# A change to a kernel

A Trainium2 kernel in raw Bass. Each change is traced through the code before it is run; then its result is given, and at the end why.

## The inputs

From the reference program:

~~~python
kernel_name = 'mk_conv_seq_d2_conv_nhwc768_r4_cd877f'
~~~

The reference program's inputs, by name, type and shape:

~~~text
x: float32 [8, 16, 16, 192]
L0_conv_qkv_w: float32 [192, 576]
L0_conv_qkv_b: float32 [576]
L0_conv_proj_w: float32 [192, 192]
L0_conv_proj_b: float32 [192]
L0_conv_rel_pos_h: float32 [27, 16]
L0_conv_rel_pos_w: float32 [27, 16]
L0_conv_norm1_w: float32 [192]
L0_conv_norm1_b: float32 [192]
L0_conv_norm2_w: float32 [192]
L0_conv_norm2_b: float32 [192]
L0_conv_fc1_w: float32 [192, 768]
L0_conv_fc1_b: float32 [768]
L0_conv_fc2_w: float32 [768, 192]
L0_conv_fc2_b: float32 [192]
L1_conv_wq: float32 [192, 576]
L1_conv_bq: float32 [576]
L1_conv_wk: float32 [192, 576]
L1_conv_bk: float32 [576]
L1_conv_wv: float32 [192, 576]
L1_conv_bv: float32 [576]
L1_conv_rel_pos_0: float32 [31, 48]
L1_conv_rel_pos_1: float32 [31, 48]
L1_conv_wo: float32 [576, 192]
L1_conv_bo: float32 [192]
L1_conv_ln1_scale: float32 [192]
L1_conv_ln1_offset: float32 [192]
L1_conv_ln2_scale: float32 [192]
L1_conv_ln2_offset: float32 [192]
L1_conv_w1: float32 [192, 768]
L1_conv_b1: float32 [768]
L1_conv_w2: float32 [768, 192]
L1_conv_b2: float32 [192]
~~~

## The kernel

This version passes the check below. Parts that the changes do not touch are left out, as marked.

~~~python
from contextlib import ExitStack
import numpy as np
import concourse.bass as bass
from concourse import mybir
F32 = mybir.dt.float32
F32R = mybir.dt.float32r
ALU = mybir.AluOpType
ACT = mybir.ActivationFunctionType
AX = mybir.AxisListType
P = 128
B, H, W, C = 8, 16, 16, 192
T = H * W
NT = T // P
CH = C // 2
# ... lines 15 to 18 left out
HEADS = 12
WS = 14
D0 = C // HEADS
D1 = 48
GH0 = CH // D0
NPAIR = HEADS // 2
N0 = WS * WS
# ... lines 26 to 29 left out
HALF = P // 2
K0ROWS = D0 + 2 * WS
# ... lines 32 to 35 left out
L0_UNITS = [("main", 4 * q + j) if s == 0 else ("rem", 2 * q + j)
            for q in range(3) for s, j in ((0, 0), (0, 1), (1, 0), (0, 2), (0, 3), (1, 1))]
class Img:
    def __init__(self, pair, par):
        self.pair, self.par = pair, par
# ... lines 41 to 45 left out
    def index0(self):
        return isinstance(self.pair, int) and self.pair == 0 and self.par == 0
# ... lines 48 to 57 left out
    for pair in range(1, B // 2 - 1):
# ... lines 59 to 67 left out
    for pair in range(1, B // 2 - 1):
# ... lines 69 to 72 left out
def build(nc, a, out):
    with ExitStack() as ctx:
# ... lines 75 to 81 left out
        def sem(name):
            return ctx.enter_context(nc.semaphore(name))
        bank = [ctx.enter_context(nc.psum_tensor(f"bank{i}", [P, 512], F32)) for i in range(8)]
        S_BANK, PT_BANK, O_BANK, G_BANK = bank[0:3], bank[3:5], bank[5], bank[6:8]
        Y_BANK = O_BANK
        x_all = sb("x_all", [P, B * NT, C])
        x_view = a["x"].rearrange("b (t r) w c -> (r w) (b t) c", t=NT)
# ... lines 89 to 117 left out
        kpad0 = sb("kpad0", [HALF + D0, NPAIR])
# ... lines 119 to 123 left out
        obias = [sb(f"obias{l}", [P, C]) for l in range(2)]
        fc2b = [sb(f"fc2b{l}", [P, C]) for l in range(2)]
        flip = sb("flip", [31, 31])
        flip27 = sb("flip27", [27, 27])
        reltab = [sb("reltab_h0", [CH, 27]), sb("reltab_w0", [CH, 27]),
                  sb("reltab_h1", [CH, 31]), sb("reltab_w1", [CH, 31])]
        blk0 = sb("blk0", [CH, GH0])
        blk1 = sb("blk1", [CH, 2])
        relw = [carve(CH, "relw_h0", WS, GH0, WS), carve(CH, "relw_w0", WS, GH0, WS)] + relw1
# ... lines 133 to 142 left out
        def transpose_halves(t):
            cols = slice(t * P, (t + 1) * P)
            return (G_BANK[0][:, cols], xhat[:, t, 0:P]), (G_BANK[1][:, cols], xhat[:, t, P:2 * P])
        def low_parts(done):
            nc.vector.tensor_tensor(xnL[:, 0, :], xnT[:, 0, :], xnH[:, 0, :].bitcast(F32), ALU.subtract).then_inc(done, 1)
            nc.vector.scalar_tensor_tensor(xnL[:, 1, :], xnH[:, 1, :].bitcast(F32), low_rows[:, 0:1], xnT[:, 1, :],
                                           ALU.mult, ALU.add).then_inc(done, 1)
# ... lines 150 to 154 left out
        xhat = sb("xhat", [P, NT, 2 * P])
# ... lines 156 to 160 left out
        QK = [sb(f"QK_{i}", [P, 2 * HEADS, T]) for i in range(2)]
        Q1 = [qk[0:K1ROWS, 0:HEADS, :] for qk in QK]
        K1 = [qk[0:K1ROWS, HEADS:2 * HEADS, :] for qk in QK]
        Q0 = [qk[:, 0:NPAIR, :] for qk in QK]
        K0 = [qk[:, NPAIR:HEADS, :] for qk in QK]
        dense = sb("dense", [CH, 2 * NPAIR, T])
# ... lines 167 to 169 left out
        KP0 = carve(P, "KP0", NPAIR, N0)
        k_const, q_const = sb("k_const", [HALF, T]), sb("q_const", [HALF, T])
        xr0 = sb("xr0", [CH, 2, NREM])
        xm0 = rel_dense[0:CH].rearrange("p g t -> p (g t)")[:, 0:2 * N0].rearrange("p (c t) -> p c t", c=2)
# ... lines 174 to 176 left out
        PTm0 = area[0:HT0, 0:HEADS * 2 * N0].rearrange("p (h k q) -> p h k q", h=HEADS, k=2)
# ... lines 178 to 181 left out
        PTr0 = area[0:NREM, HEADS * 2 * N0:HEADS * 2 * N0 + NPAIR * P].rearrange("p (h q) -> p h q", h=NPAIR)
        AO0 = area[:, HEADS * 2 * N0 + NPAIR * P:HEADS * 2 * N0 + NPAIR * P + 3 * T].rearrange("p (q t) -> p q t", q=3)
        relnat = []
        for i, (n, rep, d) in enumerate(((27, GH0, D0), (27, GH0, D0), (31, 2, D1), (31, 2, D1))):
            relnat.append(area[0:n, (16 + i) * P:(16 + i) * P + rep * d].rearrange("r (h d) -> r h d", d=d))
        nmax = sb("nmax", [P, 3, 2])
        esum = sb("esum", [P, 3, 2])
# ... lines 189 to 202 stand in the diff
        low_rows_set = sem("low_rows_set")
# ... lines 204 to 209 stand in the diff
        prep_dve = sem("prep_dve")
        prep_pool = sem("prep_pool")
        relw_h0_done = sem("relw_h0_done")
        relw_w0_done = sem("relw_w0_done")
# ... lines 214 to 219 stand in the diff
        xdone = [sem(f"xdone{i}") for i in range(4)]
        def col(v, n, off=0, p=CH):
            return v[off:off + p * n].rearrange("(c p) -> p c", p=p)
        def bcast(v, n=P):
            return v.partition_broadcast(n)
        def norm_loads(i, w_, b_):
            return [(lnw[i][:], col(a[w_], 2)), (lnb[i][:], col(a[b_], 2))]
        def chunks(dst, src):
            return [(dst[:, 0], src[0:P]), (dst[0:CB, 1], src[P:C]), (dst[CB:P, 1], src[P:C])]
        def norm_chunks(i, w_, b_):
            return chunks(lnw[i], a[w_]) + chunks(lnb[i], a[b_])
        def table_loads(i, name):
            r_, rep, d = relnat[i].shape
            return [(relnat[i], a[name].unsqueeze(1).broadcast_to([r_, rep, d]))]
        qkvb = a["L0_conv_qkv_b"]
        for_norm = [(ident[:], a["c_ident"])] + norm_loads(0, "L0_conv_norm1_w", "L0_conv_norm1_b")
        first = [(wqkv0[:], a["L0_conv_qkv_w"].rearrange("(c p) n -> p c n", p=CH)),
                 (flip27[:], a["c_flip27"]), (blk0[:], a["c_blk0"])]
        first += table_loads(0, "L0_conv_rel_pos_h") + table_loads(1, "L0_conv_rel_pos_w")
# ... lines 239 to 247 stand in the diff
                 (fc1b[0][:], col(a["L0_conv_fc1_b"], NM, p=P)), (fc1b[1][:], col(a["L1_conv_b1"], NM, p=P)),
                 (fc2b[0][:], bcast(a["L0_conv_fc2_b"])), (fc2b[1][:], bcast(a["L1_conv_b2"]))]
        chunked = chunks(fc1w[0], a["L0_conv_fc1_w"]) + norm_chunks(1, "L0_conv_norm2_w", "L0_conv_norm2_b")
# ... lines 251 to 255 left out
        for j in range(4):
            late.append((wproj0[32 * j:32 * j + D0, :, :],
                         a["L0_conv_proj_w"].rearrange("(q j d) n -> j d q n", j=4, d=D0)[j]))
            late.append((vb0[32 * j:32 * j + D0, :], qkvb[2 * C:].rearrange("(q j d) -> j d q", j=4, d=D0)[j]))
# ... lines 260 to 263 left out
        def per_head(v, heads=HEADS):
            return v.unsqueeze(1).broadcast_to([v.shape[0], heads, v.shape[1]])
        def at_remainder(tile, table, first):
            e, v = EDGE * WS, tile[K0ROWS:KR0ROWS, :].rearrange("p (r c) -> p r c", c=W)
            for lo, hi, r, c in ((0, e, slice(0, WS), slice(WS, W)), (e, 2 * e, slice(WS, H), slice(0, WS)),
# ... lines 269 to 276 stand in the diff
            eng.sem_inc(landed[name], 1)
        class Norm:
            def __init__(self, l, x_before):
# ... lines 280 to 283 left out
                self.xhat = sem(f"ln_xhat{l}")
# ... lines 285 to 293 left out
            def x(self, n, t):
                return x_all[:, bass.ds(n.at(NT, t), 1), :].rearrange("p a c -> p (a c)")
# ... lines 296 to 301 left out
            def dve_xhat(self, eng, n, transposed, per, k):
# ... lines 303 to 305 left out
                for t in range(NT):
                    if self.l == 0:
                        parts = ((xhat[:, t, 0:C], self.x(n, t)),)
                    else:
                        parts = ((xhat[:, t, 0:P], self.x(n, t)[:, 0:P]),
                                 (xhat[:, t, P:].rearrange("p (a c) -> p a c", a=2),
                                  self.x(n, t)[:, P:].unsqueeze(1).broadcast_to([P, 2, CB])))
                    for dst, src in parts:
                        norm = nc.vector.tensor_scalar(dst, src, lnag[:, t, 0:1], lnrs[:, t:t + 1],
                                                       ALU.subtract, ALU.mult)
                    norm.then_inc(self.xhat, 1)
        class Mlp:
            def __init__(self, l, func, x_sem, done, last):
                self.l, self.func, self.done, self.last = l, func, done, last
                self.norm = Norm(2 * l + 1, lambda n: (x_sem, n.at(1, 1)))
# ... lines 321 to 330 left out
            def act_weights(self, eng):
                whole, high, _ = fc1s[self.l]
                for half in (slice(0, MLP // 2), slice(MLP // 2, MLP)):
                    nc.scalar.copy(high[:, :, half], whole[:, :, half]).then_inc(self.whi, 1)
# ... lines 335 to 340 left out
            def pe_norm(self, eng, n):
                for c in range(2):
                    if n.counts(2, 0):
                        eng.wait_ge(self.xn[c], n.at(2, 0))
                    for t in range(NT):
                        eng.wait_ge(self.norm.xhat, n.at(NT, t + 1))
# ... lines 347 to 356 left out
            def dve_norm(self, eng, n):
# ... lines 358 to 360 left out
                for dst in (xnT, xnH):
                    nc.vector.tensor_scalar(dst[:, 1, :], G_BANK[1][:, 0:T], lnw[2 * self.l + 1][:, 1:2],
                                            lnb[2 * self.l + 1][:, 1:2], ALU.mult, ALU.add).then_inc(self.xn[1], 1)
# ... lines 364 to 409 left out
            def start(self, eng, which, attention, part):
                if which == "pe":
                    for b in range(2):
                        eng.wait_ge(attention.g_out[b], B * attention.G_OUTS[b])
                    self.pe_norm(eng, Img(0, 0))
                    return
                if part == "stats":
                    self.norm.dve_stats(eng, Img(0, 0))
                    return
                for b in range(2):
                    eng.wait_ge(attention.g_rdy[b], B * attention.G_USES[b])
                if which == "act":
                    self.act_norm(eng, Img(0, 0))
                elif part == "xhat":
                    self.norm.dve_xhat(eng, Img(0, 0), self.xt[1], 1, 0)
                else:
                    self.dve_norm(eng, Img(0, 0))
            def run(self, eng, which, between=None, following=None):
# ... lines 428 to 488 left out
        class Attention:
# ... lines 490 to 536 left out
            def dve_norm(self, eng, n, u):
# ... lines 538 to 542 left out
                for t in range(k):
                    nc.vector.tensor_scalar(Pb[u % 3][0:rows, t, 0:keep], Pb[u % 3][0:rows, t, 0:keep],
                                            rsum[0:rows, u % 3, t:t + 1], None, ALU.mult).then_inc(self.p_rdy, 1)
# ... lines 546 to 554 left out
            def pt_out(self, eng, n, u, copy):
# ... lines 556 to 559 left out
                copy(*self.pt_views(u)).then_inc(self.pt[self.pt_engine(u)], 1)
# ... lines 561 to 563 left out
            def pe_transpose_x(self, eng, n):
                for c in range(2):
                    self.g_free(eng, n, c, 0)
                    for t in range(NT):
                        eng.wait_ge(self.norm.xhat, n.at(NT, t + 1))
                        mm = nc.tensor.transpose(G_BANK[c][0:CH, t * P:(t + 1) * P],
                                                 xhat[:, t, c * CH:(c + 1) * CH], ident[:])
                    mm.then_inc(self.g_rdy[c], 1)
            def act_xn(self, eng, n):
# ... lines 573 to 576 left out
                nc.scalar.activation(xnT[0:CH, 0, :], G_BANK[0][0:CH, 0:T], ACT.Identity,
                                     scale=lnw[2 * self.l][:, 0:1], bias=lnb[2 * self.l][:, 0:1]).then_inc(self.g_out[0], 1)
            def dve_xn(self, eng, n):
# ... lines 580 to 583 left out
                nc.vector.tensor_scalar(xnT[0:CH, 1, :], G_BANK[1][0:CH, 0:T], lnw[2 * self.l][:, 1:2],
                                        lnb[2 * self.l][:, 1:2], ALU.mult, ALU.add).then_inc(self.g_out[1], 1)
# ... lines 586 to 588 left out
            def dve_stats(self, eng, n):
                self.norm.dve_stats(eng, n)
            def dve_xhat(self, eng, n):
                self.norm.dve_xhat(eng, n, self.g_rdy[1], self.G_USES[1], 1 - self.G_USES[1])
            def pool_xbias(self, eng, n):
                s, v = self.norm.x_before(n)
# ... lines 595 to 597 left out
                if isinstance(n.pair, int) and n.pair == 0:
                    eng.wait_ge(obias_done, 2)
                nc.gpsimd.tensor_tensor(xbias[:], x_all[:, bass.ds(n.at(NT, 0), NT), :],
                                        obias[self.l][:].unsqueeze(1).broadcast_to([P, NT, C]),
                                        ALU.add).then_inc(self.xb, 1)
            def dve_back(self, eng, n):
                eng.wait_ge(self.y, n.at(1, 1))
                eng.wait_ge(self.xb, n.at(1, 1))
# ... lines 606 to 612 stand in the diff
                    if started and k <= 2:
                        continue
                    if before_v and k == self.V_SLOT:
                        before_v(eng)
                    for f in fronts[k]:
# ... lines 618 to 635 stand in the diff
                            return n, u + k
                        return (n.next(), u + k - self.NU) if has_next else None
                    for u in range(self.NU):
                        slot(eng, n, u, has_prev, ahead)
                        if not has_next:
                            for part in {"pe": {5: ("transpose",)}, "act": {6: ("xn",)},
                                         "dve": {3: ("stats",), 4: ("xhat",), 6: ("xn",)}}[which].get(u, ()):
                                following(eng, part)
                        if has_next:
                            for f in fronts.get(u, ()):
                                if f not in (self.pe_transpose_x, self.dve_xhat, self.act_xn):
                                    f(eng, n.next())
                    if not has_next:
                        last = len(self.pv_after) - 1
                        if which == "pe":
                            self.pe_values(eng, n, last)
                            self.pe_back(eng, n)
                        elif which == "act":
# ... lines 654 to 658 left out
            def groups_at(self, n, u, has_prev):
                behind = u - self.VALUES_BEHIND
                if behind < 0:
                    return [(n.prev(), g) for g in self.pv_after.get(self.NU + behind, ())] if has_prev else []
                return [(n, g) for g in self.pv_after.get(behind, ())]
# ... lines 664 to 673 left out
            def act_slot(self, eng, n, u, has_prev, ahead):
                if ahead(u, 2):
                    self.act_exp(eng, *ahead(u, 2))
                if self.pt_engine(u) == 0:
                    self.pt_out(eng, n, u, nc.scalar.copy)
# ... lines 679 to 713 left out
        class Attention0(Attention):
# ... lines 715 to 815 left out
            def dve_ao(self, eng, n, q):
# ... lines 817 to 820 left out
                nc.vector.tensor_copy(self.ao_view(q)[:, 0:WS, 0:WS],
                                      O_BANK[:, 0:N0].rearrange("p (r c) -> p r c", c=WS)).then_inc(self.ao[1], 1)
# ... lines 823 to 843 left out
            def dve_xn(self, eng, n):
# ... lines 845 to 848 left out
                nc.vector.tensor_scalar(*self.xn_views(1), lnw[0][:, 1:2], lnb[0][:, 1:2],
                                        ALU.mult, ALU.add).then_inc(self.xmain[1], 1)
# ... lines 851 to 859 left out
            def act_q(self, eng, n, g):
# ... lines 861 to 867 left out
                nc.scalar.activation(self.qd[:, g, :], G_BANK[0][0:CH, 0:T], ACT.Identity,
                                     bias=qb0[:, g:g + 1]).then_inc(self.g_out[0], 1)
            def dve_k(self, eng, n, g):
# ... lines 871 to 875 left out
                nc.vector.tensor_scalar(self.kd[:, g, :], G_BANK[1][0:CH, 0:T], kb0[:, g:g + 1], D0 ** -0.5,
                                        ALU.add, ALU.mult).then_inc(self.g_out[1], 1)
# ... lines 878 to 891 left out
            def act_v(self, eng, n):
# ... lines 893 to 895 left out
                nc.scalar.copy(V0[n.parity][:, 0, :, 0:D0], G_BANK[0][0:HT0, 0:C].rearrange("p (h d) -> p h d", d=D0))\
                  .then_inc(self.g_out[0], 1)
                eng.wait_ge(self.g_rdy[0], n.at(6, 6))
                nc.scalar.copy(VR0[n.parity][:, :, 0:D0], G_BANK[0][0:NREM, 0:C].rearrange("p (h d) -> p h d", d=D0))\
                  .then_inc(self.g_out[0], 1)
            def dve_v(self, eng, n):
# ... lines 902 to 904 left out
                nc.vector.tensor_copy(V0[n.parity][:, 1, :, 0:D0],
                                      G_BANK[1][0:HT0, 0:C].rearrange("p (h d) -> p h d", d=D0))\
                  .then_inc(self.g_out[1], 1)
# ... lines 908 to 920 stand in the diff
                eng.wait_ge(self.g_rdy[1], n.at(5, 4))
                if n.counts(1, 0):
                    for i in range(3):
                        eng.wait_ge(self.relscat[i], n.at(16 * 4, 0))
                m = GH0 * WS
                nc.vector.tensor_copy(self.reld[0].rearrange("p g (r c) -> p g r c", c=W),
                                      G_BANK[1][0:m, :].rearrange("p (r g c) -> p g r c", g=2, c=W)).then_inc(self.g_out[1], 1)
            def act_rel(self, eng, n):
                eng.wait_ge(self.g_rdy[0], n.at(6, 4))
                if n.counts(1, 0):
                    for i in range(3):
                        eng.wait_ge(self.relscat[i], n.at(16 * 4, 0))
# ... lines 933 to 941 stand in the diff
            def sp(self, eng, after_first, after_second):
                def image(n):
                    p = n.parity
                    eng.wait_ge(self.g_out[0], n.at(6, 3))
                    land(eng, "sp")
                    eng.wait_ge(self.g_out[1], n.at(5, 3))
                    land(eng, "sp")
                    if n.counts(self.NU, -self.NU):
                        eng.wait_ge(self.s_rdy, n.at(self.NU, -self.NU))
                    land(eng, "sp")
                    if n.counts(6, -6):
                        eng.wait_ge(self.gath, n.at(6, -6))
                    land(eng, "sp")
                    for h in range(GH0):
                        at = HALF * (h % 2)
                        eng.dma_start(QK[p][at:at + D0, h // 2:2 * NPAIR:3, :],
# ... lines 958 to 966 stand in the diff
                after_second()
                for pair in range(1, B // 2):
                    image(Img(pair, 0))
                    image(Img(pair, 1))
            def pool_front(self, eng, n):
                p, e = n.parity, EDGE * WS
# ... lines 973 to 976 left out
                cuts = ((0, e, slice(0, WS), slice(WS, W)), (e, 2 * e, slice(WS, H), slice(0, WS)),
                        (2 * e, NREM, slice(WS, H), slice(WS, W)))
                def gather(dst, src, semaphore):
                    v = src.rearrange("p h (r c) -> p h r c", c=W)
                    for lo, hi, r, c in cuts:
                        nc.gpsimd.tensor_copy(dst[:, :, lo:hi].rearrange("p h (r c) -> p h r c", c=c.stop - c.start),
                                              v[:, :, r, c]).then_inc(semaphore, 1)
                gather(xr0[:, :, :], xnT[0:CH, :, :], self.xgath)
# ... lines 985 to 989 left out
                gather(KR0[p], K0[p], self.gath)
# ... lines 991 to 993 left out
                gather(QR0[p], Q0[p], self.gath)
            def setup(self):
                self.qd, self.kd = dense[:, 0:2, :], dense[:, 2:4, :]
                self.reld = [dense[0:GH0 * WS, 4 + 2 * i:6 + 2 * i, :] for i in range(2)]
# ... lines 998 to 1008 left out
        class Attention1(Attention):
# ... lines 1010 to 1050 left out
            def act_ao(self, eng, n, q):
# ... lines 1052 to 1054 left out
                nc.scalar.copy(AO1[:, q, :], O_BANK[:, 0:T]).then_inc(self.ao[0], 1)
# ... lines 1056 to 1074 left out
            def dve_xn(self, eng, n):
# ... lines 1076 to 1079 left out
                for dst, done in ((xnT, self.x_whole[1]), (xnH, self.g_out[1])):
                    nc.vector.tensor_scalar(dst[:, 1, :], G_BANK[1][:, 0:T], lnw[2][:, 1:2], lnb[2][:, 1:2],
                                            ALU.mult, ALU.add).then_inc(done, 1)
# ... lines 1083 to 1086 left out
            def pe_transpose_x(self, eng, n):
                for c in range(2):
                    self.g_free(eng, n, c, 0)
                    for t in range(NT):
                        eng.wait_ge(self.norm.xhat, n.at(NT, t + 1))
                        mm = nc.tensor.transpose(*transpose_halves(t)[c], ident[:])
                    mm.then_inc(self.g_rdy[c], 1)
            def pe_qk(self, eng, n, g):
                eng.wait_ge(self.xl, n.at(2, 2))
                for b, w_parts in enumerate((wq1s, wk1s)):
                    self.g_free(eng, n, b, 1 + g)
                    for i, (w, x) in enumerate(five(w_parts, slice(g * CH, (g + 1) * CH), xns, slice(0, T))):
                        mm = nc.tensor.matmul(G_BANK[b][0:CH, 0:T], w, x, start=(i == 0), stop=(i == 4))
                    mm.then_inc(self.g_rdy[b], 1)
            def act_q(self, eng, n, g):
# ... lines 1102 to 1107 left out
                nc.scalar.activation(self.qd[:, g, :], G_BANK[0][0:CH, 0:T], ACT.Identity,
                                     bias=qb1[:, g:g + 1]).then_inc(self.g_out[0], 1)
            def dve_k(self, eng, n, g):
# ... lines 1111 to 1114 left out
                nc.vector.tensor_scalar(self.kd[:, g, :], G_BANK[1][0:CH, 0:T], kb1[:, g:g + 1], D1 ** -0.5,
                                        ALU.add, ALU.mult).then_inc(self.g_out[1], 1)
            def pe_v(self, eng, n, t):
                half = HEADS * D1 // 2
                for b in range(2):
                    self.g_free(eng, n, b, 9 + t)
                    for i, (w, x) in enumerate(five(wv1s, slice(b * half, (b + 1) * half), xns, slice(t * P, (t + 1) * P))):
                        mm = nc.tensor.matmul(G_BANK[b][:, 0:half], x, w, start=(i == 0), stop=(i == 4))
# ... lines 1123 to 1126 left out
            def act_v(self, eng, n, t):
# ... lines 1128 to 1130 left out
                nc.scalar.copy(*self.v_views(n, t, 0)).then_inc(self.g_out[0], 1)
# ... lines 1132 to 1136 left out
            def pe_rel(self, eng, n):
                eng.wait_ge(self.g_out[0], n.at(11, 7))
                for b in range(2):
                    self.g_free(eng, n, b, 7)
                    for i in range(8):
                        for s in range(4):
                            v = self.qd[:, 3 * (s % 2):3 * (s % 2) + 3, :].rearrange("k g (r c) -> k g r c", c=W)
# ... lines 1144 to 1150 stand in the diff
                rows = slice(64 * s, 64 * s + 64)
                src = G_BANK[b][rows, 0:8 * 48]
                dst = self.reld[rows, :, :].rearrange("p g (r c) -> p g r c", c=W)
                if s == 0:
                    return dst[:, :, 8 * b:8 * b + 8, :], src.rearrange("p (r g c) -> p g r c", g=3, c=W)
                return dst[:, :, :, 8 * b:8 * b + 8], src.rearrange("p (c g r) -> p g r c", g=3, r=H)
            def act_rel(self, eng, n):
# ... lines 1158 to 1161 left out
                for s in range(2):
                    nc.scalar.copy(*self.rel_views(0, s)).then_inc(self.g_out[0], 1)
# ... lines 1164 to 1170 left out
            def sp(self, eng):
                def image(n):
# ... lines 1173 to 1175 left out
                    land(eng, "sp")
                    eng.wait_ge(self.g_out[0], n.at(11, 7))
                    land(eng, "sp")
# ... lines 1179 to 1181 left out
                    land(eng, "sp")
                    for j in range(2):
                        eng.dma_start(K1[p][0:D1, j:HEADS:2, :], self.kd[D1 * j:D1 * (j + 1), :, :]).then_inc(self.scat, 16)
                    for b in range(2):
                        eng.wait_ge(self.g_out[b], n.at(11, 9))
                        land(eng, "sp")
                    self.scatter_rel(eng, n, (0, 1))
                image(Img(0, 0))
                image(Img(0, 1))
                for pair in range(1, B // 2):
                    image(Img(pair, 0))
                    image(Img(pair, 1))
            def scatter_rel(self, eng, n, halves):
                for s in halves:
                    for j in range(2):
                        at = K1REL + H * (s // 2)
                        first = 6 * (s % 2) + j
                        eng.dma_start(Q1[n.parity][at:at + H, first:first + 5:2, :],
                                      self.reld[32 * s + H * j:32 * s + H * (j + 1), :, :])\
                           .then_inc((self.relscat, self.relscat_w)[s // 2], 16)
            def pool_front(self, eng, n):
# ... lines 1203 to 1207 left out
                self.scatter_rel(eng, n, (2, 3))
            def start(self, eng, which, mlp, part):
                n = Img(0, 0)
                if which == "pe":
                    for c in range(2):
                        eng.wait_ge(mlp.xn[c], 2 * B)
                    self.pe_transpose_x(eng, n)
                elif part == "stats":
                    self.norm.dve_stats(eng, n)
                elif part == "xhat":
                    eng.wait_ge(mlp.xt[1], B)
                    self.norm.dve_xhat(eng, n, self.g_rdy[1], 10, -9)
                else:
                    eng.wait_ge(mlp.h, NM * B)
                    (self.act_xn if which == "act" else self.dve_xn)(eng, n)
            def setup(self):
# ... lines 1224 to 1231 left out
                self.act_fronts = {2: [self.act_xn], 3: each(self.act_q, (0, 1, 2)), 4: each(self.act_q, (3, 4)),
                                   5: each(self.act_q, (5,)), 6: [self.act_rel], 7: each(self.act_v, (0,)),
                                   8: each(self.act_v, (1,))}
# ... lines 1235 to 1241 stand in the diff
        m1 = Mlp(1, ACT.Gelu_apprx_tanh, xdone[2], xdone[3], True)
        a0.setup()
        a1.setup()
        stages = (a0, m0, a1, m1)
        def stage_start(eng, i):
            if i:
                eng.wait_ge(xdone[i - 1], B)
# ... lines 1249 to 1251 left out
        zero_pad = [KP0] + [QR0[i][:, :, NREM:RPAD] for i in range(2)]
        def constant_rows(eng, copy, src, dst, done, count):
            for half in range(2):
                copy(dst[HALF * half:HALF * (half + 1)], src[:].unsqueeze(1).broadcast_to([HALF, NPAIR, T]))                    .then_inc(done, 1)
                if count:
                    eng.wait_ge(done, count + half)
        zero_v = VR0 + V0
        vbc = [area[:, 0:3 * P].rearrange("p (q m) -> p q m", q=3),
               area[:, 3 * P:(3 + NPAIR) * P].rearrange("p (q m) -> p q m", q=NPAIR)]
        tab_bank = O_BANK
# ... lines 1262 to 1302 stand in the diff
        attention1_weights = (wq1s, wk1s, wv1s)
        def weights_at(n):
            return {(0, 0): 0, (0, 1): 1, (B // 2 - 1, 0): 2}.get((n.pair, n.par))
        def act_weights1(act, n):
            if weights_at(n) is not None:
                whole, high, _ = attention1_weights[weights_at(n)]
                nc.scalar.copy(high, whole).then_inc(w1_high, 1)
        def pool_weights1(pool, n):
            if weights_at(n) is not None:
                whole, high, low = attention1_weights[weights_at(n)]
                pool.wait_ge(w1_high, weights_at(n) + 1)
# ... lines 1314 to 1322 stand in the diff
            for dst, src in for_norm:
# ... lines 1324 to 1338 stand in the diff
            a0.sp(sp, load_later, load_chunked)
            stage_start(sp, 1)
            for dst, src in rows1:
                sp.dma_start(dst, src).then_inc(ld_rows1, 16)
            a1.sp(sp)
            for n in range(B):
                sp.wait_ge(xdone[3], n + 1)
                sp.dma_start(out_view[:, bass.ds(n * NT, NT), :], x_all[:, bass.ds(n * NT, NT), :]).then_inc(out_done, 16)
            sp.wait_ge(out_done, 16 * B)
        @block.gpsimd
        def _(pool):
            nc.gpsimd.memset(mhalf[:], -0.5).then_inc(prep_pool, 1)
            for z in zero_weights:
                nc.gpsimd.memset(z[:], 0.0).then_inc(zeroed, 1)
            for z in zero_pad:
# ... lines 1354 to 1372 stand in the diff
            pool.wait_ge(ld_later, 16 * len(later))
            pool.wait_ge(ld_chunked, 16 * len(chunked))
            m0.run_pool(pool, pool_weights1, lambda e: a1.norm.pool_rstd(e, Img(0, 0)))
# ... lines 1376 to 1378 left out
            a1.run_pool(pool, following=lambda e: m1.norm.pool_rstd(e, Img(0, 0)), started=True,
# ... lines 1380 to 1383 left out
        def _(pe):
            pe.wait_ge(ld_norm, 16 * len(for_norm))
# ... lines 1386 to 1397 stand in the diff
                stage_start(pe, 2)
                pe.wait_ge(prep_pool, 3)
            a1.run(pe, "pe", started=True, before_v=v_space, following=lambda e, part: m1.start(e, "pe", a1, part))
            stage_start(pe, 3)
            m1.run(pe, "pe")
# ... lines 1403 to 1427 stand in the diff
            stage_start(act, 3)
            m1.run(act, "act")
        @block.vector
        def _(dve):
            nc.vector.memset(low_rows[0:CB], 0.0).then_inc(low_rows_set, 1)
# ... lines 1433 to 1458 stand in the diff
            a1.run(dve, "dve", started=True, following=lambda e, part: m1.start(e, "dve", a1, part))
            stage_start(dve, 3)
            m1.run(dve, "dve")
def shape_constants():
    c = {"c_ident": np.eye(P), "c_flip31": np.eye(31)[::-1], "c_flip27": np.eye(27)[::-1]}
    ch = np.arange(CH)
    c["c_blk0"] = ch[:, None] // D0 == np.arange(GH0)
    c["c_blk1"] = ch[:, None] // D1 == np.arange(2)
    t = np.arange(T)
    c["c_hot0"] = np.concatenate([np.arange(WS)[:, None] == (t // W) % WS, np.arange(WS)[:, None] == (t % W) % WS])
    c["c_hot1"] = np.concatenate([np.arange(H)[:, None] == t // W, np.arange(W)[:, None] == t % W])
    grid = t.reshape(H, W)
    parts = [grid[:WS, WS:].ravel(), grid[WS:, :WS].ravel(), grid[WS:, WS:].ravel()]
# ... lines 1472 to 1474 left out
    c["c_hotrem"] = np.concatenate([c["c_hot0"][:, rem], mask])
    c["c_qwin"] = np.concatenate([np.arange(3)[:, None] == window, np.zeros((3, RPAD - NREM))], axis=1)
    kh, kw = np.arange(N0) // WS, np.arange(N0) % WS
    pad = [kw >= EDGE, kh >= EDGE, (kh >= EDGE) | (kw >= EDGE)]
    c["c_hotpad"] = np.concatenate([np.arange(WS)[:, None] == kh, np.arange(WS)[:, None] == kw,
                                    np.where(np.stack(pad), 0.0, NEG)])
    return {k: np.ascontiguousarray(v, dtype=np.float32) for k, v in c.items()}
def kernel(**inputs):
# ... lines 1483 to 1490 left out
    out = nc.dram_tensor("out", (B, H, W, C), F32, kind="ExternalOutput").ap()
# ... lines 1492 to 1494 left out
~~~

## The check

Each version is built for the chip and then run in the instruction-level simulator with its race detector on. The run must end, and the outputs must be finite and agree with the reference within bounds. A version can fail by a data race, a semaphore race, a deadlock, NaN or inf, wrong values, a read of memory that it has not written, or a refusal by the build. The simulator fills memory that was never written with NaN and refuses most reads of bytes that still belong to an earlier tile. The race detector takes semaphore waits and drains, with what follows from them, as order. Queue order serves between TensorE's matmuls and transposes, except in the row-tile case below; on another engine it does not order a compute instruction's write after an earlier compute instruction's read, whatever the distance. It also counts as data races, when nothing orders them, two engines on one PSUM bank and 32-partition quadrant, reads included; two matmuls from different row tiles of one tiling mode into one bank and quadrant; and two Pool instructions in which different Q7 cores both read or both write the same 16 partitions, the cores being counted from each operand's start partition. A wait on an engine's compute instruction covers its earlier compute instructions. Most reads of SBUF or PSUM bytes last written under another tensor's name are refused, padding included.

## Change 1, to the kernel above

~~~diff
--- before.py
+++ after.py
@@ -189,14 +189,17 @@
         rsum = sb("rsum", [P, 3, 2])
         Pb = [sb(f"Pb{i}", [P, 2, T]) for i in range(3)]
         ld_x0 = sem("ld_x0")
+        ld_x1 = sem("ld_x1")
         ld_x = sem("ld_x")
         ld_norm = sem("ld_norm")
         ld_first = sem("ld_first")
         ld_w = sem("ld_w")
+        ld_obias = sem("ld_obias")
         ld_later = sem("ld_later")
         ld_chunked = sem("ld_chunked")
         ld_zeroed = sem("ld_zeroed")
         ld_rows0 = sem("ld_rows0")
+        ld_qrows0 = sem("ld_qrows0")
         zeroed_const = sem("zeroed_const")
         ld_const = sem("ld_const")
         zeroed = sem("zeroed")
@@ -204,6 +207,7 @@
         zeroed_pad = sem("zeroed_pad")
         zeroed_v = sem("zeroed_v")
         zeroed_even = sem("zeroed_even")
+        zeroed_even_k = sem("zeroed_even_k")
         zeroed_odd = sem("zeroed_odd")
         ld_rows1 = sem("ld_rows1")
         prep_pe = sem("prep_pe")
@@ -214,6 +218,7 @@
         relw_done = sem("relw_done")
         kpad_done = sem("kpad_done")
         obias_done = sem("obias_done")
+        tables1_done = sem("tables1_done")
         w1_high = sem("w1_high")
         w1_low = sem("w1_low")
         out_done = sem("out_done")
@@ -239,9 +244,9 @@
         first += [(qb0[:], col(qkvb, 2)), (kb0[:], col(qkvb, 2, C))]
         first += [(kpad0[HALF * j:HALF * j + D0, :], qkvb[C:2 * C].rearrange("(i j d) -> j d i", j=2, d=D0)[j])
                   for j in range(2)]
-        rest = [(flip[:], a["c_flip31"]), (blk1[:], a["c_blk1"])]
-        rest += table_loads(2, "L1_conv_rel_pos_0") + table_loads(3, "L1_conv_rel_pos_1")
-        rest += [(obias[0][:], bcast(a["L0_conv_proj_b"])), (obias[1][:], bcast(a["L1_conv_bo"]))]
+        tables_rest = [(flip[:], a["c_flip31"]), (blk1[:], a["c_blk1"])]
+        tables_rest += table_loads(2, "L1_conv_rel_pos_0") + table_loads(3, "L1_conv_rel_pos_1")
+        obias_rest = [(obias[0][:], bcast(a["L0_conv_proj_b"])), (obias[1][:], bcast(a["L1_conv_bo"]))]
         later = [(fc2w[0][:], a["L0_conv_fc2_w"].rearrange("(m p) n -> p m n", p=P)),
                  (fc2w[1][:], a["L1_conv_w2"].rearrange("(m p) n -> p m n", p=P)),
                  (qb1[:], col(a["L1_conv_bq"], NPAIR)), (kb1[:], col(a["L1_conv_bk"], NPAIR)),
@@ -269,8 +274,8 @@
                                  (2 * e, NREM, slice(WS, H), slice(WS, W))):
                 yield (v[:, r, c], table[first:first + 3, lo:hi].rearrange("p (r c) -> p r c", c=c.stop - c.start))
         first_rows = [(KP0[at + D0:at + KR0ROWS], per_head(a["c_hotpad"], NPAIR)) for at in (0, HALF)]
-        operand_rows = [(k_const[D0:K0ROWS, :], a["c_hot0"]), *at_remainder(k_const, a["c_hotrem"], 2 * WS),
-                        *at_remainder(q_const, a["c_qwin"], 0)]
+        key_rows = [(k_const[D0:K0ROWS, :], a["c_hot0"]), *at_remainder(k_const, a["c_hotrem"], 2 * WS)]
+        query_rows = list(at_remainder(q_const, a["c_qwin"], 0))
         rows1 = [(K1[i][K1REL:K1ROWS], per_head(a["c_hot1"])) for i in range(2)]
         landed = {e: sem(f"landed_{e}") for e in ("pe", "dve", "pool", "sp")}
         def land(eng, name):
@@ -606,7 +611,8 @@
                 nc.vector.tensor_tensor(x_all[:, bass.ds(n.at(NT, 0), NT), :],
                                         Y_BANK[:, 0:NT * C].rearrange("p (t c) -> p t c", t=NT), xbias[:],
                                         ALU.add).then_inc(self.done, 1)
-            def run(self, eng, which, meanwhile=None, between={}, started=False, before_v=None, following=None):
+            def run(self, eng, which, meanwhile=None, between={}, started=False, before_v=None, before_values=None,
+                    following=None):
                 fronts = {"pe": self.pe_fronts, "act": self.act_fronts, "dve": self.dve_fronts}[which]
                 slot = {"pe": self.pe_slot, "act": self.act_slot, "dve": self.dve_slot}[which]
                 for k in sorted(fronts):
@@ -618,18 +624,24 @@
                         f(eng, Img(0, 0))
                     if k in between:
                         between[k](eng)
-                if meanwhile:
+                if meanwhile and which == "act":
                     meanwhile(eng)
                 if which == "pe":
                     for u in range(3):
+                        if meanwhile and u == 2:
+                            meanwhile(eng)
                         self.pe_scores(eng, Img(0, 0), u)
                 elif which == "act":
                     for u in range(2):
                         self.act_exp(eng, Img(0, 0), u)
                 else:
                     for u in range(3):
+                        if meanwhile and u == 2:
+                            meanwhile(eng)
                         self.dve_max(eng, Img(0, 0), u)
                     self.dve_norm(eng, Img(0, 0), 0)
+                if before_values:
+                    before_values(eng)
                 def step(n, has_prev, has_next):
                     def ahead(u, k):
                         if u + k < self.NU:
@@ -908,13 +920,13 @@
             def pe_rel(self, eng, n, b):
                 eng.wait_ge(self.g_out[0], n.at(6, 3))
                 if isinstance(n.pair, int) and n.pair == 0:
-                    eng.wait_ge(relw_h0_done, WS)
-                    eng.wait_ge(relw_w0_done, WS)
+                    eng.wait_ge(relw_h0_done, 1)
+                    eng.wait_ge(relw_w0_done, 1)
                 self.g_free(eng, n, b, 3)
                 lines = G_BANK[b][0:GH0 * WS, :].rearrange("p (i x) -> p i x", i=H)
                 qv = self.qd[:, :, :].rearrange("k g (r c) -> k r g c" if b else "k g (r c) -> k c g r", c=W)
                 for i in range(WS):
-                    mm = nc.tensor.matmul(lines[:, i:H:WS, :], relw[1 - b][:, i, :, :].rearrange("k h w -> k (h w)"),
+                    mm = nc.tensor.matmul(lines[:, i:H:WS, :], relw[1 - b][:, WS - 1 - i, :, :].rearrange("k h w -> k (h w)"),
                                           qv[:, i:H:WS, :, :], start=True, stop=True)
                 mm.then_inc(self.g_rdy[b], 1)
             def dve_rel(self, eng, n):
@@ -933,9 +945,9 @@
                 m = GH0 * WS
                 nc.scalar.copy(self.reld[1].rearrange("p g (r c) -> p g r c", c=W),
                                G_BANK[0][0:m, :].rearrange("p (c g r) -> p g r c", g=2, r=H)).then_inc(self.g_out[0], 1)
-            def scatter_rel(self, eng, p, heads):
+            def scatter_rel(self, eng, p, heads, tables=(0, 1)):
                 for h in heads:
-                    for i in range(2):
+                    for i in tables:
                         at = HALF * (h % 2) + D0 + i * WS
                         eng.dma_start(Q0[p][at:at + WS, h // 2:NPAIR:3, :],
                                       self.reld[i][h * WS:(h + 1) * WS, :, :]).then_inc(self.relscat[h // 2], 16)
@@ -958,9 +970,14 @@
                                       dense[h * D0:(h + 1) * D0, 0:4, :]).then_inc(self.scat[h // 2], 16)
                     eng.wait_ge(self.g_out[1], n.at(5, 4))
                     land(eng, "sp")
+                    if n.index0():
+                        self.scatter_rel(eng, p, range(GH0), (0,))
                     eng.wait_ge(self.g_out[0], n.at(6, 4))
                     land(eng, "sp")
-                    self.scatter_rel(eng, p, range(GH0 // 2) if n.index0() else range(GH0))
+                    if n.index0():
+                        self.scatter_rel(eng, p, range(2, GH0, 2), (1,))
+                    else:
+                        self.scatter_rel(eng, p, range(GH0))
                 image(Img(0, 0))
                 after_first()
                 image(Img(0, 1))
@@ -1144,7 +1161,7 @@
                             line = 8 * b + i
                             v = v[:, :, line, :] if s < 2 else v[:, :, :, line]
                             mm = nc.tensor.matmul(G_BANK[b][32 * s:32 * s + 32, 48 * i:48 * i + 48],
-                                                  relw[2 + s // 2][:, line, :, :].rearrange("k a b -> k (a b)"), v,
+                                                  relw[2 + s // 2][:, H - 1 - line, :, :].rearrange("k a b -> k (a b)"), v,
                                                   start=True, stop=True)
                     mm.then_inc(self.g_rdy[b], 1)
             def rel_views(self, b, s):
@@ -1235,7 +1252,7 @@
                 self.dve_fronts = {0: [self.dve_stats], 1: [self.dve_xhat], 2: [self.dve_xn], 3: each(self.dve_k, (0, 1, 2)),
                                    4: each(self.dve_k, (3, 4)), 5: each(self.dve_k, (5,)), 6: [self.dve_rel],
                                    7: each(self.dve_v, (0,)), 8: each(self.dve_v, (1,))}
-        a0 = Attention0(0, lambda n: (ld_x0 if n.index0() else ld_x, 16), xdone[0], L0_UNITS, {6 * q + 5: [q] for q in range(3)})
+        a0 = Attention0(0, lambda n: ({0: ld_x0, 1: ld_x1}.get(2 * n.pair + n.par, ld_x), 16), xdone[0], L0_UNITS, {6 * q + 5: [q] for q in range(3)})
         m0 = Mlp(0, ACT.Gelu, xdone[0], xdone[1], False)
         a1 = Attention1(1, lambda n: (xdone[1], n.at(1, 1)), xdone[2], [("main", h) for h in range(HEADS)],
                         {2 * q + 1: [q] for q in range(NPAIR)})
@@ -1262,41 +1279,38 @@
         relw_spec = ((WS, GH0, blk0), (WS, GH0, blk0), (H, 2, blk1), (W, 2, blk1))
         def spread(engine, i):
             win, heads, blk = relw_spec[i]
-            for line in range(win):
-                row = reltab[i][:, win - 1 - line:2 * win - 1 - line]
-                yield engine.tensor_tensor(relw[i][:, line, :, :], row.unsqueeze(1).broadcast_to([CH, heads, win]),
-                                           blk[:].unsqueeze(2).broadcast_to([CH, heads, win]), ALU.mult)
+            windows = bass.AP(reltab[i], 0, [[2 * win - 1, CH], [1, win], [0, heads], [1, win]])
+            blocks = blk[:].unsqueeze(1).unsqueeze(3).broadcast_to([CH, win, heads, win])
+            return engine.tensor_tensor(relw[i][:, :, :, :], windows, blocks, ALU.mult)
         def table_products(layer):
             for i in (2 * layer, 2 * layer + 1):
                 n = reltab[i].shape[1]
                 nc.tensor.matmul(tab_bank[0:CH, 32 * i:32 * i + n], relnat[i].rearrange("r h d -> r (h d)"),
                                  (flip, flip27)[layer == 0][:], start=True, stop=True).then_inc(prep_pe, 1)
         def pe_meanwhile(pe):
-            pe.wait_ge(ld_w, 16 * len(rest))
-            table_products(1)
             pe.wait_ge(prep_dve, 4)
-            pe.wait_ge(prep_dve, 6)
             for l, (w, k) in enumerate(((wproj0, 3), (wo1, NPAIR))):
                 for q in range(k):
                     mm = nc.tensor.matmul(O_BANK[:, l * C:(l + 1) * C], vbc[l][:, q, :], w[:, q, :],
                                           start=(q == 0), stop=(q == k - 1))
                 mm.then_inc(prep_pe, 1)
-            pe.wait_ge(obias_done, 2)
             pe.wait_ge(kpad_done, 2)
             pe.wait_ge(ld_const, 16 * len(first_rows))
             pe.wait_ge(zeroed_pad, 3)
-        def dve_meanwhile(dve):
-            dve.wait_ge(prep_pe, 4)
-            for i in (2, 3):
-                nc.vector.tensor_copy(reltab[i][:], tab_bank[0:CH, 32 * i:32 * i + 31]).then_inc(prep_dve, 1)
+        def dve_values(dve):
+            dve.wait_ge(ld_first, 16 * len(first))
+            for at in (0, HALF):
+                nc.vector.tensor_scalar(KP0[at:at + D0], kpad0[at:at + D0].unsqueeze(2).broadcast_to([D0, NPAIR, N0]),
+                                        D0 ** -0.5, None, ALU.mult).then_inc(kpad_done, 1)
             dve.wait_ge(ld_zeroed, 16 * len(late))
             for l, (v, k) in enumerate(((vb0, 3), (vb1, NPAIR))):
                 nc.vector.tensor_copy(vbc[l], v[:].unsqueeze(2).broadcast_to([P, k, P])).then_inc(prep_dve, 1)
-            for at in (0, HALF):
-                nc.vector.tensor_scalar(KP0[at:at + D0], kpad0[at:at + D0].unsqueeze(2).broadcast_to([D0, NPAIR, N0]),
-                                        D0 ** -0.5, None, ALU.mult).then_inc(kpad_done, 1)
+            dve.wait_ge(prep_pe, 4)
+            for i in (2, 3):
+                nc.vector.tensor_copy(reltab[i][:], tab_bank[0:CH, 32 * i:32 * i + 31]).then_inc(tables1_done, 1)
+        def dve_meanwhile(dve):
             dve.wait_ge(prep_pe, 6)
-            dve.wait_ge(ld_w, 16 * len(rest))
+            dve.wait_ge(ld_obias, 32)
             for l in range(2):
                 nc.vector.tensor_tensor(obias[l][:], O_BANK[:, l * C:(l + 1) * C], obias[l][:], ALU.add)\
                   .then_inc(obias_done, 1)
@@ -1314,9 +1328,8 @@
                 nc.gpsimd.tensor_tensor(low, whole, high.bitcast(F32), ALU.subtract).then_inc(w1_low, 1)
         def dve_tables1(dve, n):
             if n.pair == 0:
-                dve.wait_ge(prep_dve, 4)
-                for instruction in spread(nc.vector, 2 + n.par):
-                    instruction.then_inc(relw_done, 1)
+                dve.wait_ge(tables1_done, 2)
+                spread(nc.vector, 2 + n.par).then_inc(relw_done, 1)
         @block.sync
         def _(sp):
             sp.dma_start(x_all[:, 0:NT, :], x_view[:, 0:NT, :]).then_inc(ld_x0, 16)
@@ -1324,15 +1337,17 @@
                 sp.dma_start(dst, src).then_inc(ld_norm, 16)
             for dst, src in first:
                 sp.dma_start(dst, src).then_inc(ld_first, 16)
-            sp.dma_start(x_all[:, NT:, :], x_view[:, NT:, :]).then_inc(ld_x, 16)
             sp.wait_ge(zeroed, len(zero_weights))
-            sp.wait_ge(zeroed_even, 4)
             for dst, src in late:
                 sp.dma_start(dst, src).then_inc(ld_zeroed, 16)
+            sp.dma_start(x_all[:, NT:2 * NT, :], x_view[:, NT:2 * NT, :]).then_inc(ld_x1, 16)
+            sp.wait_ge(zeroed_even, 2)
+            sp.wait_ge(zeroed_even_k, 2)
             def load_later():
-                sp.wait_ge(zeroed_odd, 4)
+                sp.dma_start(x_all[:, 2 * NT:, :], x_view[:, 2 * NT:, :]).then_inc(ld_x, 16)
                 for dst, src in later:
                     sp.dma_start(dst, src).then_inc(ld_later, 16)
+                sp.wait_ge(zeroed_odd, 4)
             def load_chunked():
                 for dst, src in chunked:
                     sp.dma_start(dst, src).then_inc(ld_chunked, 16)
@@ -1354,19 +1369,17 @@
                 nc.gpsimd.memset(z, 0.0).then_inc(zeroed_pad, 1)
             pool.wait_ge(prep_pool, 1)
             def tables(pool):
+                pool.wait_ge(ld_rows0, 16 * len(key_rows))
+                constant_rows(pool, nc.gpsimd.tensor_copy, k_const, K0[0], zeroed_even_k, 1)
                 pool.wait_ge(zeroed_pad, 3)
                 for dst, src in first_rows:
                     pool.dma_start(dst, src).then_inc(ld_const, 16)
-                pool.wait_ge(a0.norm.xhat, NT)
                 for z in zero_v:
                     nc.gpsimd.memset(z[:], 0.0).then_inc(zeroed_v, 1)
                 pool.wait_ge(zeroed_v, 4)
-                pool.wait_ge(ld_rows0, 16 * len(operand_rows))
+                pool.wait_ge(ld_qrows0, 16 * len(query_rows))
                 constant_rows(pool, nc.gpsimd.tensor_copy, k_const, K0[1], zeroed_odd, 1)
                 constant_rows(pool, nc.gpsimd.tensor_copy, q_const, Q0[1], zeroed_odd, 3)
-                pool.wait_ge(prep_dve, 2)
-                for instruction in spread(nc.gpsimd, 1):
-                    instruction.then_inc(relw_w0_done, 1)
                 pool.wait_ge(ld_const, 16 * len(first_rows))
             a0.run_pool(pool, following=lambda e: m0.norm.pool_rstd(e, Img(0, 0)), before_front=tables)
             stage_start(pool, 1)
@@ -1386,12 +1399,17 @@
             def tables(pe):
                 pe.wait_ge(ld_first, 16 * len(first))
                 table_products(0)
-            a0.run(pe, "pe", pe_meanwhile, {2: tables}, following=lambda e, part: m0.start(e, "pe", a0, part))
+            def tables1(pe):
+                pe.wait_ge(ld_w, 16 * len(tables_rest))
+                table_products(1)
+            def obias_read(pe):
+                pe.wait_ge(obias_done, 2)
+            a0.run(pe, "pe", pe_meanwhile, {2: tables, 7: tables1}, before_values=obias_read, following=lambda e, part: m0.start(e, "pe", a0, part))
             stage_start(pe, 1)
             pe.wait_ge(ld_later, 16 * len(later))
             pe.wait_ge(ld_chunked, 16 * len(chunked))
             m0.run(pe, "pe", following=lambda e, part: a1.start(e, "pe", m0, part))
-            pe.wait_ge(relw_done, H + W)
+            pe.wait_ge(relw_done, 2)
             pe.wait_ge(w1_low, 3)
             pe.wait_ge(ld_rows1, 16 * len(rows1))
             def v_space(pe):
@@ -1403,25 +1421,35 @@
         @block.scalar
         def _(act):
             act.wait_ge(zeroed_const, 2)
-            for dst, src in operand_rows:
+            for dst, src in query_rows:
+                act.dma_start(dst, src).then_inc(ld_qrows0, 16)
+            for dst, src in key_rows:
                 act.dma_start(dst, src).then_inc(ld_rows0, 16)
-            for dst, src in rest:
-                act.dma_start(dst, src).then_inc(ld_w, 16)
-            act.wait_ge(ld_rows0, 16 * len(operand_rows))
-            constant_rows(act, nc.scalar.copy, q_const, Q0[0], zeroed_even, 0)
+            def constant_queries(half):
+                nc.scalar.copy(Q0[0][HALF * half:HALF * (half + 1)],
+                               q_const[:].unsqueeze(1).broadcast_to([HALF, NPAIR, T])).then_inc(zeroed_even, 1)
+            act.wait_ge(ld_qrows0, 16 * len(query_rows))
+            constant_queries(0)
             act.wait_ge(ld_norm, 16 * len(for_norm))
             def loaded(act):
+                constant_queries(1)
                 act.wait_ge(ld_first, 16 * len(first))
+            def load_tables(act):
+                for dst, src in tables_rest:
+                    act.dma_start(dst, src).then_inc(ld_w, 16)
+            def load_obias(act):
+                for dst, src in obias_rest:
+                    act.dma_start(dst, src).then_inc(ld_obias, 16)
             def scatter_first(act):
                 act.wait_ge(a0.g_out[0], 4)
                 act.wait_ge(a0.g_out[1], 4)
-                a0.scatter_rel(act, 0, range(GH0 // 2, GH0))
+                a0.scatter_rel(act, 0, (0, 1, 3, 5), (1,))
                 act.wait_ge(zeroed_v, 4)
             def start_mlp0(act, part):
                 act.wait_ge(ld_later, 16 * len(later))
                 act.wait_ge(ld_chunked, 16 * len(chunked))
                 m0.start(act, "act", a0, part)
-            a0.run(act, "act", between={2: loaded, 7: scatter_first}, following=start_mlp0)
+            a0.run(act, "act", between={2: loaded, 3: load_tables, 4: load_obias, 7: scatter_first}, following=start_mlp0)
             stage_start(act, 1)
             m0.run(act, "act", act_weights1, following=lambda e, part: a1.start(e, "act", m0, part))
             a1.run(act, "act", m1.act_weights, started=True, following=lambda e, part: m1.start(e, "act", a1, part))
@@ -1433,26 +1461,25 @@
             nc.vector.memset(low_rows[CB:P], -1.0).then_inc(low_rows_set, 1)
             for z in (k_const, q_const):
                 nc.vector.memset(z[:], 0.0).then_inc(zeroed_const, 1)
-            dve.wait_ge(ld_norm, 16 * len(for_norm))
+            def scale_loaded(dve):
+                dve.wait_ge(ld_norm, 16 * len(for_norm))
             def tables(dve):
                 dve.wait_ge(ld_first, 16 * len(first))
                 dve.wait_ge(prep_pe, 2)
                 for i in (0, 1):
                     nc.vector.tensor_copy(reltab[i][:], tab_bank[0:CH, 32 * i:32 * i + 27]).then_inc(prep_dve, 1)
                 dve.wait_ge(prep_dve, 2)
-                for instruction in spread(nc.vector, 0):
-                    instruction.then_inc(relw_h0_done, 1)
-            def constant_keys(dve):
-                dve.wait_ge(ld_rows0, 16 * len(operand_rows))
-                constant_rows(dve, nc.vector.tensor_copy, k_const, K0[0], zeroed_even, 0)
+                spread(nc.vector, 0).then_inc(relw_h0_done, 1)
+                spread(nc.vector, 1).then_inc(relw_w0_done, 1)
             def zeros_there(dve):
+                dve_values(dve)
                 dve.wait_ge(zeroed_v, 4)
             def start_mlp0(dve, part):
                 dve.wait_ge(low_rows_set, 2)
                 dve.wait_ge(ld_later, 16 * len(later))
                 dve.wait_ge(ld_chunked, 16 * len(chunked))
                 m0.start(dve, "dve", a0, part)
-            a0.run(dve, "dve", dve_meanwhile, {0: constant_keys, 2: tables, 6: zeros_there},
+            a0.run(dve, "dve", dve_meanwhile, {1: scale_loaded, 2: tables, 6: zeros_there},
                    following=start_mlp0)
             stage_start(dve, 1)
             m0.run(dve, "dve", dve_tables1, following=lambda e, part: a1.start(e, "dve", m0, part))
~~~

### Trace

1. Hunks in order.
 - New semaphores: ld_x1, ld_obias, ld_qrows0, zeroed_even_k, tables1_done.
 - `rest` becomes `tables_rest` (relnat[2], relnat[3], flip, blk1) and `obias_rest`. `operand_rows` becomes `key_rows` and `query_rows`.
 - `run` calls `meanwhile` at u == 2 on PE and DVE, and gains `before_values`.
 - `pe_rel` (both layers) reads relw in reversed line order. Layer 0 waits for 1 instead of WS.
 - `scatter_rel` gains `tables`. Image 0's scatters are shared out anew between SP and ACT.
 - a0's x semaphore is chosen per image.
 - `spread` is one instruction over a hand-made access pattern on reltab.
 - Layer 1's table products move to PE `between[7]`. Their copies out of O_BANK, the vbc copies and the KP0 fill move to `dve_values`, run at DVE `between[6]`.
 - SP load order changes. K0[0]'s constants move from DVE to Pool, Q0[0]'s second half to ACT `between[2]`. Pool's wait on xhat is removed. DVE's ld_norm wait moves to `between[1]`.

2. `spread`: is the window right? The old line L held `row = reltab[:, win-1-L : 2*win-1-L]`. The new pattern `[[2*win-1, CH],[1,win],[0,heads],[1,win]]` gives line l the columns l to l+win-1, so l = win-1-L. For win=14, L=0 is l=13, columns 13..26; L=13 is l=0, columns 0..13. Last element 13+13=26 lies within 27. For win=16 the last is 30, within 31. The consumers read `WS - 1 - i` and `H - 1 - line`, the same reversal. Row steps 27 and 31 equal the reltab widths, so dim 0 steps one row. There are three free dims on each operand, and `blocks` repeats by step 0. Values agree. One increment per call matches the waits 1, 1 and `relw_done, 2`.

3. Reltab reads after writes on DVE: `dve.wait_ge(prep_dve, 2)` precedes both layer 0 spreads, and `dve.wait_ge(tables1_done, 2)` precedes the layer 1 spreads. The Trainium skill's vector page says a same-engine read after write needs such a wait; both are there.

4. Image 0 scatters. SP sends table 0 for heads 0..5 after g_out[1] ≥ 4, then table 1 for heads 2 and 4 after g_out[0] ≥ 4. ACT sends table 1 for heads 0, 1, 3, 5. Per relscat index: two heads times two tables = 4 DMAs = 64, which `16 * 4` expects. All twelve blocks appear once. Q0[0] constants precede them: SP waits `zeroed_even, 2` and `zeroed_even_k, 2`; ACT waits its own later act_rel through `g_out[0], 4`, which covers its two copies.

5. Loads. Image 0 uses ld_x0, image 1 ld_x1, others ld_x; each is one DMA of 16 and the waits are 16. ld_x is issued in `load_later`, before image 1's SP work, so image 2 can wait on it. SP's wait on zeroed_even_k depends on Pool, which depends on ld_rows0 issued early by ACT: no cycle. The ACT half in `between[2]` follows act_xn, whose inputs (x0, ld_norm) SP issued before its waits. `lnw` on DVE is first used in dve_xn; `scale_loaded` at 1 sits before it if that front is at 2, as in layer 1. Layer 0's front tables are left out.

6. KP0: Pool memsets it whole; DVE then fills rows at:at+D0. DVE has by then run dve_xhat, which needs Pool's rstd queued behind those memsets. The rstd wait itself is left out, but the old code rested on no printed direct wait either, so nothing printed shows a new hole. PE waits kpad_done 2, ld_const and zeroed_pad 3 before scores of u=2, the first "rem" unit (L0_UNITS[2]).

7. prep_pe counts: table_products(0) gives 2, table_products(1) gives 4, the two bias groups give 6. DVE waits 2, 4, 6. PE `between[7]` must be reached without DVE passing `prep_pe, 4`; PE's G bank 1 needs at most dve_rel's release for that. If dve_rel is in front 6, it precedes `zeros_there`, and no cycle forms.

8. O_BANK (tab_bank), layer 0 against layer 1: table_products(1) writes O_BANK columns 64..94 and 96..126 while DVE could be reading layer 0 columns. pe_rel waits `relw_h0_done, 1`, incremented after both reltab copies. With pe_rel in a front up to 7, that orders it.

9. O_BANK, layer 1 tables against the bias products. Does anything hold PE's bias matmuls until DVE has read the tables? DVE in `dve_values`: KP0 fills (kpad_done), then two vbc copies `.then_inc(prep_dve, 1)` taking prep_dve from 2 to 4, then `dve.wait_ge(prep_pe, 4)`, then `tensor_copy(reltab[i][:], tab_bank[0:CH, 32 * i:32 * i + 31]).then_inc(tables1_done, 1)`.
 PE in `pe_meanwhile`: `pe.wait_ge(prep_dve, 4)`, then matmuls into `O_BANK[:, l * C:(l + 1) * C]`; l=0 covers columns 0..191, including 64..126. In the old code the increments to 4 were the table copies themselves, and to 6 the vbc copies. Now 4 is reached by vbc copies that stand before the table copies. PE does not wait on tables1_done here; its only waiter is `dve_tables1`.

10. Could another path order them? Between `between[7]` and `pe_meanwhile`, PE runs remaining fronts and scores 0 and 1. Those hang on scat and relscat, sent after g_out[1] ≥ 4, which is dve_rel. If dve_rel stood in a front after 6, its completion would cover dve_values and order would follow. `zeros_there` is the hook that must precede dve_v, and layer 1 has dve_rel at 6 with V at 7; the same place in layer 0 puts dve_rel before dve_values, so g_out[1] ≥ 4 says nothing about the table copies. dve_v's release, g_out[1] = 5, is later, but no printed PE wait before the bias products needs it. The layer 0 fronts and pe_scores are left out. On the printed lines, PE's write and DVE's read share bank and quadrants 0 to 2 unordered: a PSUM conflict, and possibly overwritten tables.

11. The remaining O_BANK use is guarded: DVE waits `prep_pe, 6` and `ld_obias, 32`, and PE waits `obias_done, 2` through `before_values` before any values matmul. vbc in area is read before PE's transposes lead to PT writes.

12. Weighing: the window rewrite, scatter split and loads hold. The one open fault is step 9: the meaning of prep_dve 4 moved to the vbc copies while the table copies lost their waiter on PE. It is a data race on O_BANK, unless an unseen front order supplies the missing edge. The forecast is a race report.

Verdict before the run: it fails with a data race (chance of passing: 36 in 100).

### Result

The version failed with a data race.

~~~text
PsumBankConflict: PSUM bank conflict (core 0): PE WRITE(bank5) and the earlier DVE READ(bank5) both use PSUM bank 5, partitions 0-31, and nothing orders them: the earlier instruction is DVE instruction #25 and engine PE is only synchronized with DVE instructions through #23.
Prior Instruction I-9688 : DVE TensorCopy out=[dt.float32@reltab_w1_set:[[31, 96], [1, 31]]] in=[dt.float32@bank5_set+96:[[512, 96], [1, 31]]]  update:S[tables1_done]++1
Current Instruction I-1150 :  PE Matmult wait:S[prep_dve]>=4 out=[dt.float32@bank5_set:[[512, 128], [1, 192]]] in=[dt.float32@wproj0_set:[[576, 128], [1, 192]], dt.float32@area_set:[[6656, 128], [1, 128]]] start_tensor_calc=True stop_tensor_calc=False tile_size=(128, 128) tile_position=(0, 0) 
~~~

## Trying a fix

Step 9 found it. The PE Matmult that waits prep_dve>=4 writes bank5, O_BANK; DVE #25, the reltab_w1 copy that increments tables1_done, reads it. PE is synchronized only through #23. PE must also wait for tables1_done to reach 2 before the bias products.

~~~diff
--- before.py
+++ after.py
@@ -1290,4 +1290,5 @@
         def pe_meanwhile(pe):
             pe.wait_ge(prep_dve, 4)
+            pe.wait_ge(tables1_done, 2)
             for l, (w, k) in enumerate(((wproj0, 3), (wo1, NPAIR))):
                 for q in range(k):
~~~

The second increment of tables1_done comes from the reltab_w1 copy, so the wait covers both table reads before PE rewrites O_BANK. DVE needs only prep_pe 4 for them, which PE supplies in its hook at 7, before this wait, so no cycle appears. Counts stay unchanged. The remaining risk is a second fault in the reordered loads, constants or left-out fronts that the first report hid. Chance of passing: 82 in 100.

The patched version passed the check.

The run confirms that the added wait closes the `O_BANK` race; the patched version was not run on a chip. The patch cures the fault and gives up no legal overlap. Putting the table copies before the `vbc` copies in `dve_values` would also serve, untested. "DVE needs only prep_pe 4 for them" is too narrow: in `dve_values` the waits for `ld_first` and `ld_zeroed` also precede the copies, and SP's loads supply those two.

## Why change 1 failed

The rule that decides the case is the check's: two engines must not use one bank and quadrant when nothing orders them, whichever columns they touch; the Trainium skill's PSUM page gives the chip's side of it, that they must not do so at the same time.

In the passing kernel the table copies themselves raised `prep_dve` to 4 and the `vbc` copies raised it to 6. PE waited for both before the bias products.

That page measured a TensorE write against a VectorE read as a hardware error with wrong data, so a run on the chip can go wrong when the two overlap; a late copy would also read bias products as table values. The chip case is not run.

The trace in hindsight. The forecast of a race was right, and step 9 decided it with the exact pair. Two steps are false, and neither touches the verdict.

Step 10 says that `scat` and `relscat` are both sent after `g_out[1]` >= 4. In `sp` the `scat` DMAs stand before that wait, after `g_out[1]` >= 3, and only the `relscat` DMAs follow it.

Step 6 says "the old code rested on no printed direct wait either, so nothing printed shows a new hole". In the old code `zeros_there` ran at DVE `between[6]`, before `dve_meanwhile`, and its `dve.wait_ge(zeroed_v, 4)` covered Pool's earlier `KP0` memset. The change puts the fill ahead of that wait, so its order now rests on left-out lines.

Steps 5, 7, 8 and 10 guessed at layer 0's fronts. The result settles step 10's doubt: no other path ordered PE after the copies. The patched version passed, so the check found no race on `KP0` and no deadlock, which step 7 had excluded only under its guess.

To carry over. When a change reorders or moves the increments of a counted semaphore, check for each waiter which instructions now make up its count, and whether the access it guarded is still among them.
